# Two residual layernorm graph layers: adjacency projection, then five gated updates

A Trainium2 kernel in Tile, and a series of changes to it. Each change is traced through the code, then its result is given.

The kernel multiplies the 1024 by 1024 adjacency with four batches at a time through two nested seven-product schemes: VectorE makes the operand sums, `chain` runs the products on TensorE into the banks `pa`, `pb` and `pc`, and ScalarE copies and VectorE additions combine them. A first loop runs over four quads, and during the next `aggregate` each result is projected through the two `seeded` banks, normalised and stored in the DRAM tile `saved`; a second loop runs five gated steps per quad in `rows`, `hid` and `agg` and normalises again. `layernorm` usually appends its eight ScalarE `apply` calls and its `put` to the Python queue `waiting`, and `drain` issues them between later products, so a queued item takes its place in the code where it is popped. Data dependencies in code order supply the waits, while `tc.issue_after` and `tc.keep_in_program_order` add ordering. PSUM tags `a` and `c` have one slot each and tag `g` has three.

## The reference

~~~python
import numpy as np
import jax
import jax.numpy as jnp
def _softmax(x, axis=-1):
    return jax.nn.softmax(x, axis=axis)
def _gelu(x):
    return jax.nn.gelu(x, approximate=True)
def _silu(x):
    return jax.nn.silu(x)
def _sigmoid(x):
    return jax.nn.sigmoid(x)
def _layernorm(x, axis=-1, eps=1e-5):
    m = jnp.mean(x, axis=axis, keepdims=True)
    v = jnp.var(x, axis=axis, keepdims=True)
    return (x - m) / jnp.sqrt(v + eps)
def _scatter_add(tgt, idx, src, axis=0):
    return tgt.at[idx].add(src)
def _segment_sum(src, seg, n):
    return jax.ops.segment_sum(src, seg, n)
kernel_name = 'mk_adj_resnorm_d2_adj_128_c4e846'
def setup_inputs(seed: int = 0):
    np.random.seed(seed)
    _w = jnp.asarray
    def _rec_inputs():
        import jax
        import jax.numpy as jnp
        _gk = jax.random.key(seed)
        x = -0.0003929 + 0.9999 * jax.random.normal(jax.random.fold_in(_gk, 1), (16, 1024, 128), jnp.float32)
        _a = jax.random.bernoulli(jax.random.fold_in(_gk, 2), 0.015625, (1024, 1024))
        _a = jnp.logical_or(_a, jnp.swapaxes(_a, -1, -2))
        _a = jnp.logical_or(_a, jnp.eye(1024, dtype=bool))
        _af = _a.astype(jnp.float32)
        _af = _af * jax.random.uniform(jax.random.fold_in(_gk, 3), (1024, 1024), jnp.float32, 0.05, 0.00012207)
        adj = _af
        return x, adj
    x, adj = _rec_inputs()
    def _L0_gnn_setup():
        import jax, jax.numpy as jnp
        import numpy as np
        key = jax.random.key(seed)
        k1, k2, k3, k4 = jax.random.split(key, 4)
        B, N, F_in, F_out = (16, 8192, 128, 128)
        x = jax.random.normal(k1, (B, N, F_in), dtype=jnp.float32)
        adj = jax.random.uniform(k2, (N, N), dtype=jnp.float32) / N
        stdv = 1.0 / np.sqrt(F_in)
        weight = jax.random.uniform(k3, (F_in, F_out), dtype=jnp.float32, minval=-stdv, maxval=stdv)
        bias = jax.random.uniform(k4, (F_out,), dtype=jnp.float32, minval=-stdv, maxval=stdv)
        return {'x': x, 'adj': adj, 'weight': weight, 'bias': bias}
    _L0_gnn_all = _L0_gnn_setup()
    _L0_gnn_in = {k: v for k, v in _L0_gnn_all.items() if k in ('weight', 'bias', )}
    del _L0_gnn_all
    def _L1_gnn_setup():
        import jax, jax.numpy as jnp
        import numpy as np
        B, N, D = (32, 1024, 128)
        TIME_STEP = 5
        key = jax.random.key(seed)
        ks = jax.random.split(key, 12)
        s2 = 1.0 / np.sqrt(2 * D)
        s1 = 1.0 / np.sqrt(D)
        return {'input': jax.random.normal(ks[0], (B, N, D), jnp.float32), 'in_matrix': jax.random.uniform(ks[1], (N, N), jnp.float32), 'out_matrix': jax.random.uniform(ks[2], (N, N), jnp.float32), 'w3_w': jax.random.normal(ks[3], (D, 2 * D), jnp.float32) * s2, 'w3_b': jnp.zeros((D,), jnp.float32), 'u3_w': jax.random.normal(ks[4], (D, D), jnp.float32) * s1, 'u3_b': jnp.zeros((D,), jnp.float32), 'w4_w': jax.random.normal(ks[5], (D, 2 * D), jnp.float32) * s2, 'w4_b': jnp.zeros((D,), jnp.float32), 'w5_w': jax.random.normal(ks[6], (D, 2 * D), jnp.float32) * s2, 'w5_b': jnp.zeros((D,), jnp.float32), 'u5_w': jax.random.normal(ks[7], (D, D), jnp.float32) * s1, 'u5_b': jnp.zeros((D,), jnp.float32), 'time_step': TIME_STEP}
    _L1_gnn_all = _L1_gnn_setup()
    _L1_gnn_in = {k: v for k, v in _L1_gnn_all.items() if k in ('w3_w', 'w3_b', 'u3_w', 'u3_b', 'w4_w', 'w4_b', 'w5_w', 'w5_b', 'u5_w', 'u5_b', )}
    del _L1_gnn_all
    return {
        "x": x,
        "adj": adj,
        "L0_gnn_weight": _L0_gnn_in["weight"],
        "L0_gnn_bias": _L0_gnn_in["bias"],
        "L1_gnn_w3_w": _L1_gnn_in["w3_w"],
        "L1_gnn_w3_b": _L1_gnn_in["w3_b"],
        "L1_gnn_u3_w": _L1_gnn_in["u3_w"],
        "L1_gnn_u3_b": _L1_gnn_in["u3_b"],
        "L1_gnn_w4_w": _L1_gnn_in["w4_w"],
        "L1_gnn_w4_b": _L1_gnn_in["w4_b"],
        "L1_gnn_w5_w": _L1_gnn_in["w5_w"],
        "L1_gnn_w5_b": _L1_gnn_in["w5_b"],
        "L1_gnn_u5_w": _L1_gnn_in["u5_w"],
        "L1_gnn_u5_b": _L1_gnn_in["u5_b"],
    }
def reference(x, adj, L0_gnn_weight, L0_gnn_bias, L1_gnn_w3_w, L1_gnn_w3_b, L1_gnn_u3_w, L1_gnn_u3_b, L1_gnn_w4_w, L1_gnn_w4_b, L1_gnn_w5_w, L1_gnn_w5_b, L1_gnn_u5_w, L1_gnn_u5_b):
    import jax
    import jax.numpy as jnp
    def _L0_gnn_ref(x, adj, weight, bias):
        import jax, jax.numpy as jnp
        import numpy as np
        support = jnp.einsum('bnf,fo->bno', x, weight)
        output = jnp.einsum('nm,bmo->bno', adj, support)
        return output + bias
    def _L1_gnn_ref(input, in_matrix, out_matrix, w3_w, w3_b, u3_w, u3_b, w4_w, w4_b, w5_w, w5_b, u5_w, u5_b, time_step):
        import jax, jax.numpy as jnp
        import numpy as np
        B, N, D = (32, 1024, 128)
        TIME_STEP = 5
        def step(h, _):
            m_in = jnp.einsum('nm,bmd->bnd', in_matrix, h)
            m_out = jnp.einsum('nm,bmd->bnd', out_matrix, h)
            av = jnp.concatenate([m_in, m_out], axis=-1)
            u3 = h @ u3_w.T + u3_b
            z = jax.nn.sigmoid(av @ w3_w.T + w3_b + u3)
            r = jax.nn.sigmoid(av @ w4_w.T + w4_b + u3)
            hv = jnp.tanh(av @ w5_w.T + w5_b + (r * h @ u5_w.T + u5_b))
            h = (1.0 - z) * h + z * hv
            return (h, None)
        h, _ = jax.lax.scan(step, input, None, length=time_step)
        return h
    x = _layernorm(x + _L0_gnn_ref(x, adj, L0_gnn_weight, L0_gnn_bias), axis=-1)
    x = _layernorm(x + _L1_gnn_ref(x, adj, adj, L1_gnn_w3_w, L1_gnn_w3_b, L1_gnn_u3_w, L1_gnn_u3_b, L1_gnn_w4_w, L1_gnn_w4_b, L1_gnn_w5_w, L1_gnn_w5_b, L1_gnn_u5_w, L1_gnn_u5_b, 5), axis=-1)
    return x
~~~

## The kernel

This version passes the check below.

~~~python
from collections import deque
from contextlib import ExitStack
import concourse.bass as bass
import concourse.tile as tile
from concourse import mybir
from concourse.bass import ts
from concourse.masks import make_identity
from concourse._compat import with_exitstack
F32 = mybir.dt.float32
AF = mybir.ActivationFunctionType
ALU = mybir.AluOpType
EPS = 1e-5
STEPS = 5
QUAD = 4
@with_exitstack
def kernel_body(
    ctx: ExitStack,
    tc: tile.TileContext,
    x: bass.AP,
    adj: bass.AP,
    w0: bass.AP,
    b0: bass.AP,
    w3_w: bass.AP,
    w3_b: bass.AP,
    u3_w: bass.AP,
    u3_b: bass.AP,
    w4_w: bass.AP,
    w4_b: bass.AP,
    w5_w: bass.AP,
    w5_b: bass.AP,
    u5_w: bass.AP,
    u5_b: bass.AP,
    out: bass.AP,
):
    nc = tc.nc
    B, N, D = x.shape
    P = 128
    C = N // P
    HALF = N // 2
    QT = N // 4
    CH = C // 2
    assert D == P and N == 1024 and B % QUAD == 0
    NQ = B // QUAD
    PSUM = bass.MemoryType.PSUM
    const = ctx.enter_context(tc.tile_pool(name="const", bufs=1))
    work = ctx.enter_context(tc.tile_pool(name="work", bufs=1))
    dram = ctx.enter_context(tc.tile_pool(name="dram", bufs=1, space=bass.MemoryType.DRAM))
    ps_m = ctx.enter_context(tc.tile_pool(name="ps_m", bufs=1, space=PSUM))
    ps_g = ctx.enter_context(tc.tile_pool(name="ps_g", bufs=3, space=PSUM))
    rows = const.tile([P, QUAD, C, D], F32, name="rows")
    hid = const.tile([P, QUAD, N], F32, name="hid")
    agg = const.tile([P, QUAD, N], F32, name="agg")
    tsum = const.tile([P, 4, 2, CH, D], F32, name="tsum")
    first = const.tile([P, 2, N], F32, name="first")
    hvs = const.tile([P, 2, HALF], F32, name="hvs")
    inner = [const.tile([P, 4, 2, 2, D], F32, name=f"inner{i}") for i in range(2)]
    ypad = [const.tile([P, C, D], F32, name=f"ypad{i}") for i in range(2)]
    z_of = [tsum[:, i].rearrange("p k c d -> p (k c d)") for i in (1, 0)]
    rh_of = [tsum[:, i].rearrange("p k c d -> p (k c d)") for i in (2, 3)]
    hid_rows = hid.rearrange("p b (c d) -> p b c d", c=C)
    saved = dram.tile([B, P, N], F32, name="saved")
    seeded = [ps_m.tile([P, HALF], F32, name=f"seeded{i}") for i in range(2)]
    pb = ps_m.tile([P, HALF], F32, name="pb")
    def bank(name):
        return ps_g.tile([P, HALF], F32, tag="g", name=name)
    def as_rows(b, src):
        return src[b].rearrange("(p c) d -> p c d", c=C)
    def load(q, dst, src_of, ks=range(QUAD)):
        for k in ks:
            nc.sync.dma_start(dst[:, k], src_of(q * QUAD + k))
    def x_rows(b):
        return as_rows(b, x)
    def saved_rows(b):
        return saved[b].rearrange("p (c d) -> p c d", c=C)
    queues = (nc.sync, nc.scalar)
    adj_rows = adj.rearrange("(p c) m -> c p m", c=C)
    raws = [agg[:, c] if c < CH else hid[:, c - CH] for c in range(C)]
    for h in range(2):
        for c in range(h * CH, h * CH + CH):
            queues[c % 2].dma_start(raws[c], adj_rows[c])
        for k in (2 * h, 2 * h + 1):
            queues[k % 2].dma_start(rows[:, k], x_rows(k))
    ident = const.tile([P, P], F32, name="ident")
    make_identity(nc, ident)
    blk = [const.tile([P, 2, CH, HALF], F32, name=f"a{i}") for i in range(2)]
    s1 = const.tile([P, CH, HALF], F32, name="s1")
    s2 = const.tile([P, CH, HALF], F32, name="s2")
    s4 = const.tile([P, CH, HALF], F32, name="s4")
    outer = {
        1: blk[0][:, 0], 2: blk[0][:, 1], 3: s4, 4: blk[1][:, 1], 5: s1, 6: s2, 7: blk[1][:, 0],
    }
    e12 = const.tile([P, 2, 4, 2, QT], F32, name="e12")
    extra = {n: const.tile([P, 3, 2, QT], F32, name=f"e{n}") for n in range(3, 8)}
    extra.update({1: e12[:, 0], 2: e12[:, 1]})
    def quarter(n, i, j):
        return outer[n][:, 2 * j : 2 * j + 2, ts(i, QT)]
    left = {}
    for n in outer:
        e = extra[n]
        left[n] = {
            1: quarter(n, 0, 0), 2: quarter(n, 0, 1), 3: e[:, 2], 4: quarter(n, 1, 1),
            5: e[:, 0], 6: e[:, 1], 7: e[:, 3] if n < 3 else quarter(n, 1, 0),
        }
    def left_sums(a11, a12, a21, a22, s1, s2, s3, s4):
        nc.vector.tensor_add(s1, a21, a22)
        nc.vector.tensor_sub(s2, s1, a11)
        nc.vector.tensor_sub(s4, a12, s2)
        return nc.vector.tensor_sub(s3, a11, a21)
    def inner_left(n):
        lt = left[n]
        left_sums(lt[1], lt[2], quarter(n, 1, 0), lt[4], lt[5], lt[6], lt[7], lt[3])
    def inner_left_12():
        a = [[blk[0][:, :, 2 * j : 2 * j + 2, ts(i, QT)] for j in range(2)] for i in range(2)]
        return left_sums(*a[0], *a[1], e12[:, :, 0], e12[:, :, 1], e12[:, :, 3], e12[:, :, 2])
    def turn_adj(c):
        cols = raws[c].rearrange("p (q k) -> p k q", k=C)
        i, at = divmod(c, CH)
        for j in range(2):
            pt = bank(f"pt_adj_{c}_{j}")
            pt3 = pt.rearrange("p (k q) -> p k q", k=CH)
            for k in range(CH):
                nc.tensor.transpose(pt3[:, k, :], cols[:, j * CH + k, :], ident)
            dst = blk[i][:, j, :, ts(at, P)]
            if j == 0 and i == 0:
                nc.vector.tensor_copy(dst, pt3)
            else:
                nc.scalar.copy(dst, pt3)
    for t in (pb, *seeded):
        for k in range(CH):
            nc.tensor.matmul(t[:, ts(k, P)], ident, ident, start=(k == 0), stop=True,
                             skip_group_check=True)
    for c in range(CH):
        turn_adj(c)
    last_left = inner_left_12()
    w0_sb = const.tile([P, D], F32, name="w0_sb")
    b0_bc = const.tile([P, D], F32, name="b0_bc")
    bias = const.tile([P, 8], F32, name="bias")
    bz = const.tile([P, 1], F32, name="bz")
    br = const.tile([P, 1], F32, name="br")
    bh = const.tile([P, 1], F32, name="bh")
    power = const.tile([P, C], F32, name="power")
    nc.vector.memset(power, -0.5)
    w_t = {n: const.tile([P, D], F32, name=f"{n}_t") for n in ("w3", "w4", "w5", "u3", "u5")}
    def layer0_weights():
        nc.sync.dma_start(w0_sb, w0)
        nc.sync.dma_start(b0_bc, bass.AP(tensor=b0.tensor, offset=b0.offset, ap=[[0, P], [1, D]]))
    raw_of = {
        "w3": (w3_w, hvs[:, 0, : 2 * D]), "w4": (w4_w, hvs[:, 0, 2 * D :]),
        "w5": (w5_w, hvs[:, 1, : 2 * D]), "u3": (u3_w, hvs[:, 1, 2 * D : 3 * D]),
        "u5": (u5_w, hvs[:, 1, 3 * D :]),
    }
    def load_layer1_weights():
        for j, v in enumerate((w3_b, w4_b, w5_b, u3_b, u5_b)):
            nc.sync.dma_start(bias[:, j : j + 1], v[:, None])
        for w, raw in raw_of.values():
            nc.sync.dma_start(raw, w)
    def layer1_weights():
        tc.keep_in_program_order(nc.vector.tensor_add(bz, bias[:, 0:1], bias[:, 3:4]))
        nc.vector.tensor_add(br, bias[:, 1:2], bias[:, 3:4])
        nc.vector.tensor_add(bh, bias[:, 2:3], bias[:, 4:5])
        for name, (w, raw) in raw_of.items():
            if w.shape[1] == 2 * D:
                tc.keep_in_program_order(
                    nc.vector.tensor_add(raw[:, :D], raw[:, :D], raw[:, D : 2 * D])
                )
            pt = bank(f"pt_{name}")
            tc.keep_in_program_order(nc.tensor.transpose(pt[:, :P], raw[:, :D], ident))
            nc.vector.tensor_copy(w_t[name], pt[:, :P])
    def layernorm(y, tag, store, now=False):
        n = y.shape[1]
        stats = work.tile([P, n, 6], F32, tag=f"stats{n}", bufs=2, name=f"stats_{tag}")
        mv = work.tile([P, n, 2], F32, tag=f"mv{n}", bufs=2, name=f"mv_{tag}")
        for c in range(n):
            nc.vector.bn_stats(stats[:, c, :], y[:, c, :])
            nc.vector.bn_aggr(mv[:, c, :], stats[:, c, :])
        rstd = work.tile([P, n], F32, tag=f"rstd{n}", bufs=6, name=f"rstd_{tag}")
        shift = work.tile([P, n], F32, tag=f"shift{n}", bufs=6, name=f"shift_{tag}")
        nc.gpsimd.tensor_scalar(rstd, mv[:, :, 1], EPS, None, ALU.add)
        nc.gpsimd.tensor_tensor(rstd, rstd, power[:, :n], ALU.pow)
        nc.gpsimd.tensor_tensor(shift, mv[:, :, 0], rstd, ALU.mult)
        nc.gpsimd.tensor_scalar(shift, shift, -1.0, None, ALU.mult)
        def apply(c):
            return nc.scalar.activation(
                y[:, c, :], y[:, c, :], AF.Identity,
                bias=shift[:, c : c + 1], scale=rstd[:, c : c + 1],
            )
        def put():
            nc.sync.dma_start(store, y)
        if now:
            for c in range(n):
                apply(c)
            put()
        else:
            for c in range(n):
                waiting.append((slot[0], lambda c=c: tc.keep_in_program_order(apply(c))))
            waiting.append((slot[0], put))
    waiting = deque()
    slot = [0]
    def drain(n, age=3):
        slot[0] += 1
        while waiting and n > 0 and slot[0] - waiting[0][0] >= age:
            waiting.popleft()[1]()
            n -= 1
    def inner_sums(xs, dst):
        nc.vector.tensor_sub(dst[0], xs(0, 1), xs(0, 0))
        nc.vector.tensor_sub(dst[1], xs(1, 1), dst[0])
        nc.vector.tensor_sub(dst[2], xs(1, 1), xs(0, 1))
        nc.vector.tensor_sub(dst[3], xs(1, 0), dst[1])
    def blocks_of(src, ns):
        halves = src.rearrange("p b (h j c) d -> p b h j c d", h=2, j=2)
        if ns == (1, 2):
            return lambda j, k: halves[:, k, :, j]
        if ns == (3,):
            return lambda j, k: halves[:, 2 + k, 1:2, j]
        at = {(6, 7): slice(1, 3), (5, 4): slice(0, 4, 3)}[ns]
        return lambda j, k: tsum[:, at, k, 2 * j : 2 * j + 2]
    def sums_of(src, ns):
        t = inner[0 if ns in ((1, 2), (6, 7)) else 1]
        inner_sums(blocks_of(src, ns), [t[:, i, : len(ns)] for i in range(4)])
    def outer_sums(src, early=True, late=True):
        lo, hi = src[:, 0:2], src[:, 2:4]
        if early:
            nc.vector.tensor_sub(tsum[:, 2], hi[:, :, CH:], hi[:, :, :CH])
            nc.vector.tensor_add(tsum[:, 1], tsum[:, 2], lo[:, :, :CH])
        if late:
            nc.vector.tensor_sub(tsum[:, 0], hi[:, :, :CH], lo[:, :, :CH])
            nc.vector.tensor_sub(tsum[:, 3], lo[:, :, CH:], tsum[:, 1])
    def chain(tag, src, ns, results, hooks, order=(1, 5, 6, 2, 7, 3, 4)):
        xs = blocks_of(src, ns)
        t = inner[0 if ns in ((1, 2), (6, 7)) else 1]
        w = len(ns) * QT
        right = {
            1: xs(0, 0), 2: xs(1, 0), 3: xs(1, 1), 4: t[:, 3], 5: t[:, 0], 6: t[:, 1], 7: t[:, 2],
        }
        def flat(t):
            return t[:, :w].rearrange("p (o q) -> p o q", o=len(ns))
        pa = ps_m.tile([P, HALF], F32, tag="a", name=f"pa_{tag}")
        pc = ps_m.tile([P, HALF], F32, tag="c", name=f"pc_{tag}")
        fa, fb, fc = flat(pa), flat(pb), flat(pc)
        x11, x12, x21, x22 = results(0, 0), results(0, 1), results(1, 0), results(1, 1)
        after = {
            1: lambda: nc.scalar.copy(fb, fa),
            5: lambda: nc.scalar.copy(x22, fc),
            6: lambda: nc.scalar.copy(x12, fb),
            2: lambda: nc.scalar.copy(x11, fa),
            7: lambda: nc.vector.tensor_add(x22, fb, x22),
            3: lambda: nc.vector.tensor_add(x12, fc, x12),
            4: lambda: nc.scalar.copy(x21, fb),
        }
        bank_of = {1: pa, 2: pa, 5: pc, 3: pc, 6: pb, 7: pb, 4: pb}
        for a in order:
            for hook in hooks.get(a, ()):
                hook()
            for o, n in enumerate(ns):
                for c in range(2):
                    nc.tensor.matmul(
                        bank_of[a][:, ts(o, QT)], right[a][:, o, c, :], left[n][a][:, c, :],
                        start=(a in (1, 5) and o == 0 and c == 0), stop=(c == 1),
                        skip_group_check=True,
                    )
            with tc.high_priority():
                after[a]()
            drain(3 if len(ns) == 2 else 1)
        for hook in hooks.get("end", ()):
            hook()
    def aggregate(tag, src, hooks):
        c12 = agg[:, 2:4, :HALF]
        room = src.rearrange("p b c d -> p b (c d)")
        def two(t):
            return t.rearrange("p (k n) -> p k n", k=2)
        def into(t):
            v = t.rearrange("p o (k i n) -> p o k i n", k=2, i=2)
            return lambda i, k: v[:, :, k, i]
        chain(f"12_{tag}", src, (1, 2), into(first), hooks.get(12, {}))
        sums_of(src, (6, 7))
        nc.vector.tensor_add(agg[:, 0:2, :HALF], two(first[:, 0]), two(first[:, 1]))
        chain(
            f"3_{tag}", src, (3,), lambda i, k: agg[:, 2 + k : 3 + k, ts(i, QT)], hooks.get(3, {}),
        )
        sums_of(src, (5, 4))
        p6, p7, p5, p4 = (room[:, k] for k in range(4))
        chain(f"67_{tag}", src, (6, 7), into(room[:, 0:2]), hooks.get(67, {}))
        nc.vector.tensor_add(p6, p6, first[:, 0])
        nc.vector.tensor_add(p7, p7, p6)
        nc.vector.tensor_add(c12, c12, two(p6))
        chain(
            f"54_{tag}", src, (5, 4), into(room[:, 2:4]), hooks.get(54, {}),
            order=(1, 5, 6, 2, 7, 4, 3),
        )
        for dst, a, b in ((0, p7, p4), (1, p7, p4), (2, p7, p5), (3, p7, p5)):
            cols = ts(dst % 2, HALF)
            nc.vector.tensor_add(agg[:, dst, HALF:], a[:, cols], b[:, cols])
            if dst >= 2:
                nc.vector.tensor_add(agg[:, dst, :HALF], agg[:, dst, :HALF], p5[:, cols])
    def project(q, k, y):
        b = q * QUAD + k
        for h in range(2):
            po = seeded[h]
            po3 = po.rearrange("p (k d) -> p k d", k=CH)
            with tc.high_priority():
                nc.scalar.copy(po3, b0_bc[:, None, :].broadcast_to([P, CH, D]))
            for c in range(CH):
                nc.tensor.matmul(
                    po3[:, c, :], agg[:, k, ts(h * CH + c, P)], w0_sb, start=False, stop=True,
                    skip_group_check=True,
                )
            with tc.high_priority():
                nc.vector.tensor_add(y[:, ts(h, CH), :], po3, y[:, ts(h, CH), :])
        layernorm(y, f"0_{b}", saved_rows(b))
    def gate_half(tag, k, h):
        z, rh = z_of[k % 2], rh_of[k % 2]
        cols = ts(h, HALF)
        pu = bank(f"pu_{tag}_{k}_{h}")
        pz = seeded[h]
        nc.tensor.matmul(
            pu, w_t["u3"], hid[:, k, cols], start=True, stop=True, skip_group_check=True
        )
        nc.scalar.copy(pz, pu)
        nc.tensor.matmul(
            pu, w_t["w4"], agg[:, k, cols], start=False, stop=True, skip_group_check=True
        )
        nc.scalar.activation(rh[:, cols], pu, AF.Sigmoid, bias=br)
        nc.vector.tensor_mul(rh[:, cols], rh[:, cols], hid[:, k, cols])
        nc.tensor.matmul(
            pz, w_t["w3"], agg[:, k, cols], start=False, stop=True, skip_group_check=True
        )
        nc.scalar.activation(z[:, cols], pz, AF.Sigmoid, bias=bz)
    def gates(tag, k):
        for h in range(2):
            gate_half(tag, k, h)
    def update(tag, k):
        z, rh = z_of[k % 2], rh_of[k % 2]
        for h in range(2):
            cols = ts(h, HALF)
            ph = bank(f"ph_{tag}_{k}_{h}")
            nc.tensor.matmul(ph, w_t["w5"], agg[:, k, cols], start=True, stop=False)
            nc.tensor.matmul(ph, w_t["u5"], rh[:, cols], start=False, stop=True)
            hv = hvs[:, h]
            nc.scalar.activation(hv, ph, AF.Tanh, bias=bh)
            nc.vector.tensor_sub(hv, hv, hid[:, k, cols])
            nc.vector.tensor_mul(hv, hv, z[:, cols])
            nc.vector.tensor_add(hid[:, k, cols], hid[:, k, cols], hv)
    def turn(name, src):
        pt = bank(name)
        pt3 = pt.rearrange("p (k q) -> p k q", k=CH)
        for c in range(CH):
            nc.tensor.transpose(pt3[:, c, :], src(c), ident)
        return pt3
    def back_to_rows(tag, k):
        for h in range(2):
            pt = turn(f"pt_{tag}_{k}_{h}", lambda c: hid[:, k, ts(h * CH + c, P)])
            nc.scalar.copy(rows[:, k, ts(h, CH), :], pt)
    def to_hidden(q, k):
        for h in range(2):
            pt = turn(f"pt0_{q}_{k}_{h}", lambda c: rows[:, k, h * CH + c, :])
            nc.scalar.copy(hid[:, k, ts(h, HALF)], pt.rearrange("p k q -> p (k q)"))
    def finish(q, k, y, now=False, parts=1):
        b = q * QUAD + k
        dst = as_rows(b, out)
        for h in range(2):
            cols = ts(h, CH)
            pt = turn(f"pt1_{b}_{h}", lambda c: hid[:, k, ts(h * CH + c, P)])
            with tc.high_priority():
                nc.vector.tensor_add(y[:, cols, :], pt, y[:, cols, :])
            if parts == 2:
                layernorm(y[:, cols, :], f"1_{b}_{h}", dst[:, cols, :], now)
        if parts == 1:
            layernorm(y, f"1_{b}", dst, now)
    def call(f, *args):
        return lambda: f(*args)
    def projections(q):
        room = rooms[q % 2]
        ys = [ypad[0], ypad[1], room[:, 2], room[:, 3]]
        for k in (2, 3):
            nc.sync.dma_start(ys[k], x_rows(q * QUAD + k))
        return {a: [call(project, q, k, ys[k])] for k, a in enumerate((5, 2, 3, "end"))}
    rooms = [rows, hid_rows]
    def turn_rest():
        for c in range(CH, C):
            turn_adj(c)
    def outer_left():
        left_sums(outer[1], outer[2], outer[7], outer[4], s1, s2, outer[7], s4)
        inner_left(3)
    for q in range(NQ):
        room = rooms[q % 2]
        hooks = {}
        if q == 0:
            hooks[12] = {
                5: [turn_rest],
                6: [outer_left, call(sums_of, rows, (3,))],
                7: [call(outer_sums, rows), call(inner_left, 6), call(inner_left, 7)],
            }
            hooks[67] = {1: [call(inner_left, 5), call(inner_left, 4)]}
            layer0_weights()
            with tc.issue_after(last_left.ins):
                sums_of(rows, (1, 2))
        else:
            hooks[12] = projections(q - 1)
            hooks[12][6] = [call(sums_of, room, (3,)), call(outer_sums, room, False, True)]
        def fetch(q=q):
            drain(99, 0)
            for k in range(2):
                nc.sync.dma_start(ypad[k], x_rows(q * QUAD + k))
            if q + 1 < NQ:
                load(q + 1, rooms[(q + 1) % 2], x_rows)
            else:
                load(0, rows, saved_rows)
            if q == 0:
                load_layer1_weights()
        def ahead(room):
            sums_of(room, (1, 2))
            outer_sums(room, True, False)
        hooks.setdefault(67, {})["end"] = [fetch]
        hooks[54] = {7: [call(ahead, rooms[(q + 1) % 2])]}
        if q == 1:
            hooks[54][4] = [layer1_weights]
        aggregate(f"x{q}", room, hooks)
    y_of = [ypad[0], ypad[1], hvs.rearrange("p h (c d) -> p (h c) d", c=CH), ypad[0]]
    def finish_early(q, k):
        nc.sync.dma_start(y_of[k], saved_rows(q * QUAD + k))
        finish(q, k, y_of[k])
    for q in range(NQ):
        for s in range(STEPS):
            tag = f"{q}_{s}"
            if s == 0:
                hooks = {54: {}}
                if q == 0:
                    hooks[12] = projections(NQ - 1)
                    hooks[12][6] = [call(sums_of, rows, (3,)), call(outer_sums, rows, False, True)]
                else:
                    load(q, rows, saved_rows)
                    sums_of(rows, (1, 2))
                    sums_of(rows, (3,))
                    outer_sums(rows)
                    hooks[12] = {
                        a: [call(finish_early, q - 1, k)] for k, a in ((1, 5), (2, 2), (3, "end"))
                    }
                hooks[3] = {6: [call(to_hidden, q, 0)], 7: [call(to_hidden, q, 1)]}
                hooks[67] = {
                    4: [call(to_hidden, q, 2)], "end": [call(drain, 99, 0), call(to_hidden, q, 3)],
                }
            else:
                def rest(tag=tag):
                    back_to_rows(tag, 3)
                    sums_of(rows, (3,))
                    outer_sums(rows)
                hooks = {12: {6: [call(back_to_rows, tag, 2)], 7: [rest]}, 54: {}}
            hooks[54][4] = [call(gate_half, tag, 0, 0)]
            aggregate(tag, rows, hooks)
            at = f"{q}_{s + 1}"
            last = s == STEPS - 1
            end = last and q == NQ - 1
            if end:
                load(q, rows, saved_rows)
            gate_half(tag, 0, 1)
            gates(tag, 1)
            update(tag, 0)
            gates(tag, 2)
            update(tag, 1)
            if end:
                finish(q, 0, rows[:, 0], True)
            elif last:
                finish_early(q, 0)
            else:
                back_to_rows(at, 0)
            gates(tag, 3)
            update(tag, 2)
            if not last:
                back_to_rows(at, 1)
                sums_of(rows, (1, 2))
            if end:
                with tc.high_priority():
                    update(tag, 3)
                for k in (1, 2):
                    finish(q, k, rows[:, k], True)
                finish(q, 3, rows[:, 3], True, 2)
            else:
                update(tag, 3)
_INS = [
    "x", "adj", "L0_gnn_weight", "L0_gnn_bias",
    "L1_gnn_w3_w", "L1_gnn_w3_b", "L1_gnn_u3_w", "L1_gnn_u3_b", "L1_gnn_w4_w", "L1_gnn_w4_b",
    "L1_gnn_w5_w", "L1_gnn_w5_b", "L1_gnn_u5_w", "L1_gnn_u5_b",
]
_OUTS = [((16, 1024, 128), "float32")]
def kernel(**inputs):
    import numpy as _np
    import concourse.bacc as _bacc
    import concourse.tile as _tile
    from concourse import mybir as _mybir
    from concourse.bass_utils import run_bass_kernel_spmd as _run
    nc = _bacc.Bacc("TRN2", target_bir_lowering=False, num_devices=1)
    arrays, args = {}, []
    for name in _INS:
        a = _np.ascontiguousarray(inputs[name])
        arrays[f"in_{name}_dram"] = a
        args.append(nc.dram_tensor(f"in_{name}_dram", a.shape, _mybir.dt.from_np(a.dtype), kind="ExternalInput").ap())
    for i, (shape, dtype) in enumerate(_OUTS):
        dt = _mybir.dt.from_np(_np.dtype(dtype))
        args.append(nc.dram_tensor(f"out_{i}_dram", shape, dt, kind="ExternalOutput").ap())
    with _tile.TileContext(nc) as tc:
        kernel_body(tc, *args)
    r = _run(nc, [arrays], core_ids=[0])
    got = tuple(r.results[0][f"out_{i}_dram"] for i in range(len(_OUTS)))
    return got[0]
~~~

## The check

Each version is built for the chip and then run in the instruction-level simulator with its race detector on. The run must end, and the outputs must be finite and agree with the reference within bounds. A version can fail by a data race (a PSUM bank conflict among them), a semaphore race, a deadlock, NaN or inf, wrong values, a read of memory that it has not written, or a refusal by the build. The simulator fills memory that was never written with NaN and refuses most reads of bytes that still belong to an earlier tile. Tile gives a tile its slot at its first write; tiles of one tag take their slots in the order in which the code first writes them, while other ready work may be reordered; a deadlock over slots is found when the kernel is built.

## Change 1, to the kernel above

~~~diff
--- before.py
+++ after.py
@@ -156,8 +156,8 @@
             nc.sync.dma_start(raw, w)
     def layer1_weights():
         tc.keep_in_program_order(nc.vector.tensor_add(bz, bias[:, 0:1], bias[:, 3:4]))
-        nc.vector.tensor_add(br, bias[:, 1:2], bias[:, 3:4])
-        nc.vector.tensor_add(bh, bias[:, 2:3], bias[:, 4:5])
+        tc.keep_in_program_order(nc.vector.tensor_add(br, bias[:, 1:2], bias[:, 3:4]))
+        tc.keep_in_program_order(nc.vector.tensor_add(bh, bias[:, 2:3], bias[:, 4:5]))
         for name, (w, raw) in raw_of.items():
             if w.shape[1] == 2 * D:
                 tc.keep_in_program_order(
@@ -298,7 +298,9 @@
             po = seeded[h]
             po3 = po.rearrange("p (k d) -> p k d", k=CH)
             with tc.high_priority():
-                nc.scalar.copy(po3, b0_bc[:, None, :].broadcast_to([P, CH, D]))
+                tc.keep_in_program_order(
+                    nc.scalar.copy(po3, b0_bc[:, None, :].broadcast_to([P, CH, D]))
+                )
             for c in range(CH):
                 nc.tensor.matmul(
                     po3[:, c, :], agg[:, k, ts(h * CH + c, P)], w0_sb, start=False, stop=True,
~~~

The change wraps the `br` and `bh` additions in `layer1_weights`, and the copy of `b0_bc` into `po3` in `project`, in `tc.keep_in_program_order`. Two things are to be checked: whether every instruction now kept in order waits only on work that the code writes before it, and whether the copy into `seeded[h]` still lands after the last read of that bank's earlier contents and before the `w0_sb` matmuls.

`layer1_weights` is called once, at `q == 1` through `hooks[54][4]`. `br` adds columns 1 and 3 of `bias`, and `bh` adds columns 2 and 4; the five loads that fill columns 0 to 4 stand in `load_layer1_weights`, which `fetch` calls at `q == 0`. `br` and `bh` are single `const` tiles and wait for no other tile's slot. The copy reads `b0_bc`, loaded by `layer0_weights()` before the first `aggregate`, while the first `project` is written at `q == 1`. Each kept instruction therefore waits only on earlier lines.

`seeded[h]` is one tile for the whole kernel. For the first `project` it holds the identity matmuls' output, which nothing reads; after that its earlier contents are last read by the preceding `project`'s `nc.vector.tensor_add` of `po3` into `y`, written before this copy, so the copy waits for that read. The four `w0_sb` matmuls cover 4 × 128 = 512 columns, are written after the copy and overlap it, so they wait in turn. The Trainium skill's page "PSUM — Partial Sum Buffer" says ScalarE writes leave the written-bits alone; the identity matmuls set them, and no later `start=True` touches this bank, so the matmuls add to the bias.

Verdict: it passes the check.

Result: the version passed the check.

## Change 2, to the kernel above

~~~diff
--- before.py
+++ after.py
@@ -370,7 +370,7 @@
         return lambda: f(*args)
     def projections(q):
         room = rooms[q % 2]
-        ys = [ypad[0], ypad[1], room[:, 2], room[:, 3]]
+        ys = [ypad[0], ypad[1], room[:, 0], room[:, 1]]
         for k in (2, 3):
             nc.sync.dma_start(ys[k], x_rows(q * QUAD + k))
         return {a: [call(project, q, k, ys[k])] for k, a in enumerate((5, 2, 3, "end"))}
~~~

The change makes `projections` load and process the x rows of `k` 2 and 3 in `room[:, 0]` and `room[:, 1]` instead of `room[:, 2]` and `room[:, 3]`. Two things are to be checked: whether the previous `aggregate` has finished with `p6` and `p7` before the loads land there, and whether each queued `apply` and `put` on these rows is issued before `to_hidden` or `load` rewrites them.

`p6` and `p7` are `room[:, 0]` and `room[:, 1]`. `aggregate` last reads `p6` in the addition into `c12` and `p7` in the additions into `agg[:, dst, HALF:]` at its end, and `projections` is called in a later pass, so its two loads wait for those reads. The first place holds.

Each `layernorm` appends nine entries: eight `apply` and one `put`. In the `projections(NQ - 1)` pass `room` is `hid_rows`, so k = 2 (batch 14) works in `hid[:, 0]` and k = 3 (batch 15) in `hid[:, 1]`. With age 3, chain 12 pops three entries after each of products 2, 7, 3 and 4, which makes 12. Chain 3 pops one per product, and `to_hidden(q, 0)` runs before its product 6, when 14 are popped. The first 18 entries belong to k = 0 and 1.

All nine entries of k = 2 are still queued when `to_hidden` overwrites `hid[:, 0]`. `to_hidden(q, 1)` overwrites `hid[:, 1]` after 16 pops, with k = 3 equally untouched. The later `apply` calls rescale the hidden states of batches 0 and 1, and `put` stores those as `saved` rows 14 and 15.

Verdict: it gives wrong values.

Result: the version gave wrong values.

~~~text
output 0 (16, 1024, 128): relative error 4.994e-01 (under 2e-2 is asked for); farthest at (14, 231, 111): 2.1295340061187744 for -4.634607791900635
~~~

## Change 3, to the kernel above

~~~diff
--- before.py
+++ after.py
@@ -370,7 +370,7 @@
         return lambda: f(*args)
     def projections(q):
         room = rooms[q % 2]
-        ys = [ypad[0], ypad[1], room[:, 2], room[:, 3]]
+        ys = [ypad[0], ypad[1], room[:, 0], room[:, 1]]
         for k in (2, 3):
             nc.sync.dma_start(ys[k], x_rows(q * QUAD + k))
         return {a: [call(project, q, k, ys[k])] for k, a in enumerate((5, 2, 3, "end"))}
@@ -392,8 +392,7 @@
             }
             hooks[67] = {1: [call(inner_left, 5), call(inner_left, 4)]}
             layer0_weights()
-            with tc.issue_after(last_left.ins):
-                sums_of(rows, (1, 2))
+            sums_of(rows, (1, 2))
         else:
             hooks[12] = projections(q - 1)
             hooks[12][6] = [call(sums_of, room, (3,)), call(outer_sums, room, False, True)]
~~~

The change moves the last two `projections` buffers to `room[:, 0]` and `room[:, 1]`, and issues the first `sums_of(rows, (1, 2))` without `tc.issue_after`. Two things are to be checked: whether the queued `apply` and `put` work on those buffers is issued before `to_hidden` writes `hid[:, 0]` and `hid[:, 1]`, and whether `sums_of` needs no ordering behind `last_left` beyond its data dependencies.

In the pass that projects the last quad, `projections(NQ - 1)` takes `room` as `hid_rows`, so `project` for k = 2 and 3, batches 14 and 15, leaves its sums in `hid[:, 0]` and `hid[:, 1]`. Each of the four calls queues eight `apply` and one `put`. The `drain` calls of chain 12 release 12 entries, and chain 3 releases one per product in the order 1, 5, 6, 2, 7.

`hooks[3]` writes `hid[:, 0]` before product 6, after 14 releases, and `hid[:, 1]` before product 7, after 16. Entries 1 to 18 belong to k = 0 and 1, so entries 19 to 36 all follow those writes. They normalise the transposed state of batches 0 and 1 with foreign statistics, and `put` stores it into `saved[14]` and `saved[15]`. The first place breaks.

`sums_of(rows, (1, 2))` reads `rows` and writes `inner[0]`; the subtraction behind `last_left` reads `blk[0]` and writes `e12`. They share no bytes, and the loads of `rows` are tracked, so that ordering was not needed. The output rows of the four batches are wrong.

Verdict: it gives wrong values.

Result: the version gave wrong values.

~~~text
output 0 (16, 1024, 128): relative error 4.994e-01 (under 2e-2 is asked for); farthest at (14, 231, 111): 2.1295340061187744 for -4.634608268737793
~~~

## Change 4, to the kernel above

~~~diff
--- before.py
+++ after.py
@@ -156,8 +156,8 @@
             nc.sync.dma_start(raw, w)
     def layer1_weights():
         tc.keep_in_program_order(nc.vector.tensor_add(bz, bias[:, 0:1], bias[:, 3:4]))
-        nc.vector.tensor_add(br, bias[:, 1:2], bias[:, 3:4])
-        nc.vector.tensor_add(bh, bias[:, 2:3], bias[:, 4:5])
+        tc.keep_in_program_order(nc.vector.tensor_add(br, bias[:, 1:2], bias[:, 3:4]))
+        tc.keep_in_program_order(nc.vector.tensor_add(bh, bias[:, 2:3], bias[:, 4:5]))
         for name, (w, raw) in raw_of.items():
             if w.shape[1] == 2 * D:
                 tc.keep_in_program_order(
@@ -414,7 +414,11 @@
         hooks[54] = {7: [call(ahead, rooms[(q + 1) % 2])]}
         if q == 1:
             hooks[54][4] = [layer1_weights]
-        aggregate(f"x{q}", room, hooks)
+        if q == 0:
+            with tc.issue_after(last_left.ins):
+                aggregate(f"x{q}", room, hooks)
+        else:
+            aggregate(f"x{q}", room, hooks)
     y_of = [ypad[0], ypad[1], hvs.rearrange("p h (c d) -> p (h c) d", c=CH), ypad[0]]
     def finish_early(q, k):
         nc.sync.dma_start(y_of[k], saved_rows(q * QUAD + k))
~~~

The change keeps the `br` and `bh` additions in program order and traces the whole first `aggregate` call, hooks included, inside `tc.issue_after(last_left.ins)`. Two things are to be checked: whether `last_left` depends on no instruction traced inside that block, and whether the `br` and `bh` additions, kept between `bz` and the weight sums, wait only on work that the code writes earlier.

`last_left` is the final `tensor_sub` of `inner_left_12()`. It reads `blk[0]`, filled by `turn_adj(0)` to `turn_adj(3)`, and writes `e12`. The eight `pt_adj` tiles behind those calls share three `g` slots; each is released by one copy written directly after its transposes. All of this stands before the loop. The block adds an edge to `last_left` from every VectorE instruction that the first `aggregate` traces, such as `outer_left`, the sums and the combining additions. Later `g` tiles, those of `turn_rest`, are first written after the eight. Every new edge points from a later line to an earlier one, so `last_left` depends on nothing inside.

`layer1_weights` runs once, at `q == 1` in chain 54. `load_layer1_weights`, called by `fetch` at `q == 0`, fills `bias` columns 0 to 4 and the raw weights in `hvs`. `br` reads columns 1 and 3, `bh` columns 2 and 4, and both outputs are single `const` tiles. Between `bz` and the three half sums they wait only on those earlier loads, so the order closes no circle.

Verdict: it passes the check.

Result: the version passed the check.

## Change 5, to the kernel above

~~~diff
--- before.py
+++ after.py
@@ -398,7 +398,6 @@
             hooks[12] = projections(q - 1)
             hooks[12][6] = [call(sums_of, room, (3,)), call(outer_sums, room, False, True)]
         def fetch(q=q):
-            drain(99, 0)
             for k in range(2):
                 nc.sync.dma_start(ypad[k], x_rows(q * QUAD + k))
             if q + 1 < NQ:
@@ -410,10 +409,10 @@
         def ahead(room):
             sums_of(room, (1, 2))
             outer_sums(room, True, False)
-        hooks.setdefault(67, {})["end"] = [fetch]
-        hooks[54] = {7: [call(ahead, rooms[(q + 1) % 2])]}
+        hooks.setdefault(67, {})[7] = [fetch]
+        hooks[54] = {2: [call(ahead, rooms[(q + 1) % 2])]}
         if q == 1:
-            hooks[54][4] = [layer1_weights]
+            hooks[54][7] = [layer1_weights]
         aggregate(f"x{q}", room, hooks)
     y_of = [ypad[0], ypad[1], hvs.rearrange("p h (c d) -> p (h c) d", c=CH), ypad[0]]
     def finish_early(q, k):
~~~

The change drops `drain(99, 0)` from `fetch`, moves `fetch` to product 7 of chain 67, `ahead` to product 2 of chain 54, and `layer1_weights` to product 7 there. Two things are to be checked: whether `waiting` holds no `apply` or `put` on `ypad` or the reloaded room when `fetch` issues its loads, and whether chain 54 reads nothing in `inner[0]` or `tsum` that `ahead` writes.

Each `project` queues nine entries, eight `apply` and one `put`, so four calls queue 36. Chain 12 pops three after each of products 2, 7, 3 and 4, giving 12; chain 3 pops one after each of its seven products, giving 19. `fetch` now runs before product 7 of chain 67, when products 1, 5, 6 and 2 have popped 12 more, giving 31. The entries on `ypad` are the first 18 and are gone. The five left are `apply` for c = 4 to 7 and the `put` of k = 3.

At `q` = 2 those belong to batch 7 in `hid_rows[:, 3]`. `fetch` calls `load(q + 1, rooms[(q + 1) % 2], x_rows)`, which puts batch 15 of `x` there first. The remaining four `apply` calls then scale batch 15's chunks with batch 7's statistics, and `put` stores that mixture as `saved[7]`.

`ahead` writes `inner[0]`, `tsum[:, 2]` and `tsum[:, 1]`. Chain 54 reads `inner[1]` and, through `slice(0, 4, 3)`, `tsum` 0 and 3, so the second place holds. The second layer starts batch 7 from foreign rows.

Verdict: it gives wrong values.

Result: the version gave wrong values.

~~~text
output 0 (16, 1024, 128): relative error 5.027e-01 (under 2e-2 is asked for); farthest at (7, 411, 99): -3.9197449684143066 for 2.451045513153076
~~~

## Change 6, on top of change 4

~~~diff
--- before.py
+++ after.py
@@ -156,8 +156,8 @@
             nc.sync.dma_start(raw, w)
     def layer1_weights():
         tc.keep_in_program_order(nc.vector.tensor_add(bz, bias[:, 0:1], bias[:, 3:4]))
-        tc.keep_in_program_order(nc.vector.tensor_add(br, bias[:, 1:2], bias[:, 3:4]))
-        tc.keep_in_program_order(nc.vector.tensor_add(bh, bias[:, 2:3], bias[:, 4:5]))
+        nc.vector.tensor_add(br, bias[:, 1:2], bias[:, 3:4])
+        nc.vector.tensor_add(bh, bias[:, 2:3], bias[:, 4:5])
         for name, (w, raw) in raw_of.items():
             if w.shape[1] == 2 * D:
                 tc.keep_in_program_order(
@@ -298,7 +298,9 @@
             po = seeded[h]
             po3 = po.rearrange("p (k d) -> p k d", k=CH)
             with tc.high_priority():
-                nc.scalar.copy(po3, b0_bc[:, None, :].broadcast_to([P, CH, D]))
+                tc.keep_in_program_order(
+                    nc.scalar.copy(po3, b0_bc[:, None, :].broadcast_to([P, CH, D]))
+                )
             for c in range(CH):
                 nc.tensor.matmul(
                     po3[:, c, :], agg[:, k, ts(h * CH + c, P)], w0_sb, start=False, stop=True,
~~~

The change takes `tc.keep_in_program_order` off the `br` and `bh` additions and puts it on the copy of `b0_bc` into `po3` in `project`. Two things are to be checked: whether the kept copy, issued under `tc.high_priority`, waits only on work written before it, and whether `br` and `bh` are still complete before the first activation in `gate_half` or `update` that reads them.

The kept copy reads `b0_bc`, whose load in `layer0_weights()` stands before the first `aggregate`. It writes `seeded[h]`, allocated once in `ps_m` and first written by four identity matmuls near the top, so it waits for no slot. The previous use of the bank is those identity matmuls for the first `project`, and after that the preceding `project`: four `w0_sb` matmuls and the `tensor_add` that reads `po3`, both written earlier. The other kept ScalarE work in these passes is the `apply` calls that `drain` has popped, whose `y`, `shift` and `rstd` come from a `layernorm` written at least three drains before. `tc.high_priority()` removes no dependency and adds none on a later line, so the first place holds.

`layer1_weights` writes `br` and `bh` once, at `q == 1` in chain 54; the block `tc.issue_after(last_left.ins)` covers only `q == 0`. The first reader of `br` is the Sigmoid activation of `gate_half(tag, 0, 0)`, hooked in chain 54 of the second layer's first `aggregate`. `bh` is first read by the Tanh in `update`, later still. Both activations name the tile as `bias=`, so each waits for its VectorE addition.

Verdict: it passes the check.

Result: the version passed the check.

## Change 7, on top of change 6

~~~diff
--- before.py
+++ after.py
@@ -156,8 +156,8 @@
             nc.sync.dma_start(raw, w)
     def layer1_weights():
         tc.keep_in_program_order(nc.vector.tensor_add(bz, bias[:, 0:1], bias[:, 3:4]))
-        nc.vector.tensor_add(br, bias[:, 1:2], bias[:, 3:4])
-        nc.vector.tensor_add(bh, bias[:, 2:3], bias[:, 4:5])
+        tc.keep_in_program_order(nc.vector.tensor_add(br, bias[:, 1:2], bias[:, 3:4]))
+        tc.keep_in_program_order(nc.vector.tensor_add(bh, bias[:, 2:3], bias[:, 4:5]))
         for name, (w, raw) in raw_of.items():
             if w.shape[1] == 2 * D:
                 tc.keep_in_program_order(
~~~

The change wraps the `br` and `bh` additions in `layer1_weights` in `tc.keep_in_program_order`, beside the already kept `bz` addition and `po3` copy. Two things are to be checked: whether the loads into `bias` that these additions read are written earlier in the code, and whether the kept instructions on all engines, the `pt` transposes included, can issue in program order without waiting on a later one.

`load_layer1_weights` fills `bias` columns 0 to 4 by five loads and the raw weights in `hvs` by five more. `fetch` calls it at `q == 0`, at the end of chain 67. The additions stand in `layer1_weights`, called at `q == 1` in chain 54: `br` reads columns 1 and 3, `bh` columns 2 and 4. The loads are a whole pass earlier in the code.

Before that point in the `q == 1` pass stand eight `po3` copies and 32 `apply` calls on ScalarE. The queue of 36 entries has popped 19 by the end of chain 3, and chain 67 takes three per product, so it is empty after six products, before chain 54. Then come `bz`, `br` and `bh`, the three half sums on VectorE and five `pt` transposes on TensorE. Each `pt` takes one of three `g` slots; the fourth and fifth need an earlier tile released, which its `nc.vector.tensor_copy(w_t[name], pt[:, :P])`, written directly behind its transpose, provides. The 16 `pt_adj` tiles end in the first pass. Each kept instruction waits on earlier lines only, so the order can issue.

Verdict: it passes the check.

Result: the version passed the check.

## Change 8, to the kernel above

~~~diff
--- before.py
+++ after.py
@@ -375,30 +375,31 @@
             nc.sync.dma_start(ys[k], x_rows(q * QUAD + k))
         return {a: [call(project, q, k, ys[k])] for k, a in enumerate((5, 2, 3, "end"))}
     rooms = [rows, hid_rows]
-    def turn_rest():
+    sums_of(rows, (1, 2))
+    def rest_of_left():
         for c in range(CH, C):
             turn_adj(c)
-    def outer_left():
         left_sums(outer[1], outer[2], outer[7], outer[4], s1, s2, outer[7], s4)
         inner_left(3)
+        sums_of(rows, (3,))
+        outer_sums(rows)
+        inner_left(6)
+        inner_left(7)
+        layer0_weights()
     for q in range(NQ):
         room = rooms[q % 2]
         hooks = {}
         if q == 0:
-            hooks[12] = {
-                5: [turn_rest],
-                6: [outer_left, call(sums_of, rows, (3,))],
-                7: [call(outer_sums, rows), call(inner_left, 6), call(inner_left, 7)],
-            }
+            hooks[12] = {2: [rest_of_left]}
             hooks[67] = {1: [call(inner_left, 5), call(inner_left, 4)]}
-            layer0_weights()
-            with tc.issue_after(last_left.ins):
-                sums_of(rows, (1, 2))
         else:
+            sums_of(room, (1, 2))
+            sums_of(room, (3,))
+            outer_sums(room)
             hooks[12] = projections(q - 1)
-            hooks[12][6] = [call(sums_of, room, (3,)), call(outer_sums, room, False, True)]
+        if q == 1:
+            hooks[67] = {2: [layer1_weights]}
         def fetch(q=q):
-            drain(99, 0)
             for k in range(2):
                 nc.sync.dma_start(ypad[k], x_rows(q * QUAD + k))
             if q + 1 < NQ:
~~~

The change gathers the remaining adjacency work in `rest_of_left`, computes sums before each later `aggregate`, adds a `layer1_weights` hook in chain 67, and removes `drain(99, 0)` from `fetch`. Two things are to be checked: whether `waiting` is empty of work on the buffers `fetch` reloads, and whether each `raw[:, :D]` is the sum of the loaded weight halves, each taken once, when the final `w_t` is written.

Four `project` calls queue 36 entries per pass. Chain 12 pops 12 and chain 3 pops seven, leaving 17; chain 67 pops up to three after each of its seven products, and six of them suffice. `fetch` is still hooked at `"end"` of chain 67, so `waiting` is already empty there without the removed `drain(99, 0)`. The first place holds.

`load_layer1_weights` writes each `raw` once, at `q == 0`. At `q == 1` the new line `hooks[67] = {2: [layer1_weights]}` calls `layer1_weights` in chain 67, and the unchanged line `hooks[54][4] = [layer1_weights]` calls it again in chain 54. The addition is in place: `raw[:, :D]` receives `raw[:, :D]` plus `raw[:, D : 2 * D]`. With halves A and B, the first call leaves A + B and the second leaves A + 2B.

The second call transposes that value and overwrites `w_t` for `w3`, `w4` and `w5`; `u3` and `u5` are not summed, and `bz`, `br` and `bh` are recomputed unchanged. `agg` feeds both halves of `av`, so A + B is required. Every gate and candidate of the second layer uses wrong weights.

Verdict: it gives wrong values.

Result: the version gave wrong values.

~~~text
output 0 (16, 1024, 128): relative error 2.432e-01 (under 2e-2 is asked for); farthest at (2, 498, 18): -0.4830586314201355 for -1.545204997062683
~~~
